# A change to a kernel

A Trainium2 kernel in raw Bass. Each change is traced through the code before it is run; then its result is given, and at the end why.

## The inputs

From the reference program:

~~~python
kernel_name = 'mk_metaformer_d2_conv_nchw128_r4_d44d09'
~~~

The reference program's inputs, by name, type and shape:

~~~text
x: float32 [8, 32, 24, 24]
L0_conv_W_trans: float32 [96, 32]
L0_ffn_gate_w: float32 [16, 32]
L0_ffn_gate_b: float32 [16]
L0_ffn_weight1: float32 [16, 33, 128]
L0_ffn_weight2: float32 [16, 129, 32]
L1_conv_Wconv: float32 [32, 32]
L1_conv_bconv: float32 [32]
L1_conv_Wa: float32 [81, 81]
L1_conv_ba: float32 [81]
L1_conv_Wb: float32 [81, 81]
L1_conv_bb: float32 [81]
L1_conv_Wc: float32 [81, 81]
L1_conv_bc: float32 [81]
L1_ffn_ffn_w1: float32 [33, 19, 32, 128]
L1_ffn_ffn_b1: float32 [33, 19, 128]
L1_ffn_ffn_w2: float32 [33, 19, 128, 32]
L1_ffn_ffn_b2: float32 [33, 19, 32]
L1_ffn_wq: float32 [33, 19, 32, 32]
L1_ffn_wk: float32 [33, 19, 32, 32]
L1_ffn_wv: float32 [33, 19, 32, 32]
L1_ffn_wo: float32 [33, 19, 32, 32]
L1_ffn_attn_mask: bool [33, 19]
L1_ffn_ffn_mask: bool [33, 19]
~~~

## The kernel

This version passes the check below. Parts that the changes do not touch are left out, as marked.

~~~python
from contextlib import ExitStack
import concourse.bass as bass
import numpy as np
from concourse import mybir
B, C, HH, WW = 8, 32, 24, 24
S = HH * WW
P = 128
TB = P // C
T = B // TB
HS = S // 2
HEADS, HD, NBR = 4, C // 4, 9
PW = WW + 2
QS = S // 4
TRI = 3
E_, H1, K_ = 16, 128, 8
SC_, NCH = 96, S // 96
FULL, TAIL = S // P, S % P
R, NP = 9, 3
R2, NPT = R * R, NP * NP
RV = HH // NP
V2 = RV * RV
BAND = NP * V2
GRP = P // NPT
NGRP = -(-B * C // GRP)
GW = GRP * NPT
ALL = NGRP - 1
END = B * C - ALL * GRP
GW_END = END * NPT
GV, GV_END = GW + V2, GW_END + V2
NB_, NOPS = 33, 19
MWORDS = -(-NB_ * NOPS // 4)
NONE = 4 * 1000
INV = 1.0 / R
_COLS = [("idn", P), ("cen", P), ("mean", T * 32), ("heads", T * P), ("hsum", T * 32), ("own", B), ("blk", GV), ("blk_end", GV_END),
# ... lines 35 to 39 left out
NCST = _o
# ... lines 41 to 43 left out
    def put(name, a):
        t[:a.shape[0], OFF[name][0]:OFF[name][0] + a.shape[1]] = a
# ... lines 46 to 71 left out
def row_table():
    return 4 * np.arange(NB_ * NOPS, dtype=np.float32)[None, :]
def metaformer(nc, x, L0_conv_W_trans, L0_ffn_gate_w, L0_ffn_gate_b, L0_ffn_weight1, L0_ffn_weight2,
# ... lines 75 to 78 left out
    ALU, ACT, AX = mybir.AluOpType, mybir.ActivationFunctionType, mybir.AxisListType
    ctx = ExitStack()
    with ctx:
        def sb(name, shape, dt=f32):
            return ctx.enter_context(nc.sbuf_tensor(name, shape, dt))
        def sem(name):
            return ctx.enter_context(nc.semaphore(name))
        cst = sb("cst", [P, NCST])
        def con(name, rows=P, first=0):
            return cst[first:first + rows, OFF[name][0]:OFF[name][1]]
        idn = con("idn")
        prods = sb("prods", [P, T, NBR + 1, S])
        x_in = prods[:, :, NBR, :]
        xs = [None] + [sb(f"x{i}", [P, T, S]) for i in (1, 2, 3)]
        sq = sb("sq", [P, T, S])
        xc = sb("xc", [P, T, S])
        std = sb("std", [P, QS])
        rstd = sb("rstd", [P, QS])
        y = sb("y", [P, T, S])
        q_sb = sb("q_sb", [P, T, S])
        kpad = sb("kpad", [P, T, HH + 2, PW])
        vpad = sb("vpad", [P, T, HH + 2, PW])
        w_nat = sb("w_nat", [96, C])
        gw_nat = sb("gw_nat", [E_, C])
        wc_nat = sb("wc_nat", [C, C])
        qkv_bd = sb("qkv_bd", [P, 3, P])
        gate_bd = sb("gate_bd", [P, T, P])
        conv_bd = sb("conv_bd", [P, P])
        att = sb("att", [P, NBR, QS])
        attn = sb("attn", [P, NBR, QS])
        smax2 = sb("smax2", [P, 2, QS])
        smax = sb("smax", [P, QS])
        srec = sb("srec", [P, QS])
        gb = sb("gb", [P, 1])
        logit = sb("logit", [P, S])
# ... lines 114 to 140 left out
        uT = prods[:, 0, 0:7, :].rearrange("k n s -> k (n s)")
        gram = sb("gram", [GW, NGRP, GV])
        yvT = prods[0:V2, 1, 4:8, :].rearrange("k n s -> k (n s)")
        h = sb("h", [P, T, S])
        x3b = sb("x3b", [P, T, S])
        fw1 = sb("fw1", [P, H1])
        fw2 = sb("fw2", [H1, C])
        fb1 = sb("fb1", [H1, 1])
        fb2 = sb("fb2", [P, 1])
        fb2_row = sb("fb2_row", [1, C])
        one = sb("one", [1, 1])
        tok_h = sb("tok_h", [H1, 1])
        token = sb("token", [1, C])
        relu_h = prods[:, 0, 0:B, :]
        tab = sb("tab", [1, 1])
        eps5 = sb("eps5", [P, 1])
        eps6 = sb("eps6", [P, 1])
        mask32 = sb("mask32", [1, 2, MWORDS], i32)
        mask8 = mask32[:, :, :].bitcast(u8)
        maskf = sb("maskf", [1, 2, NB_ * NOPS])
        both = sb("both", [1, NB_ * NOPS])
        anyf = sb("anyf", [1, NB_ * NOPS])
        rowc = sb("rowc", [1, NB_ * NOPS])
        code = sb("code", [1, NB_, NOPS])
        rmax = sb("rmax", [1, 8])
        ridx = sb("ridx", [1, 8], u32)
        x2_row = sb("x2_row", [1, C])
        cand = sb("cand", [1, NB_])
        late = sb("late", [1, NB_])
        nextf = sb("nextf", [1, 1])
        ctrl = sb("ctrl", [1, 1], i32)
# ... lines 172 to 178 left out
        prow = prods[0:SC_, 0, 1, :]
        arow = prods[0:SC_, 0, 2, :]
        rsum = sb("rsum", [SC_, 1])
        rrec = sb("rrec", [SC_, 1])
        aT = q_sb[0:SC_, 1, :].rearrange("k (c q) -> k c q", c=NCH)
        oT = prods[0:C, 0, 3, :]
        aw = sb("aw", [C, 4, C])
        PS = ctx.enter_context(nc.psum_tensor("PS", [P, 8, 512], f32))
        x_ld = [sem(f"x_ld{i}") for i in range(3)]
        c0_in, c1_in, c2_in, gb_ld, w_ld, wconv_ld, ew_ld, mask_ld, out_st = (
            sem(n) for n in ("c0_in", "c1_in", "c2_in", "gb_ld", "w_ld", "wconv_ld", "ew_ld", "mask_ld", "out_st"))
        border0, sq_set, eps_set, bd_zero, xT_ones, code_st = (
            sem(n) for n in ("border0", "sq_set", "eps_set", "bd_zero", "xT_ones", "code_st"))
        wT_done, wT_copied, mab_done, mab_copied = (
            sem(n) for n in ("wT_done", "wT_copied", "mab_done", "mab_copied"))
        xc_rdy, xc_copied, sq_rdy, var_rdy, std_rdy, rstd_rdy, rwide_rdy, y_rdy = (
            sem(n) for n in ("xc_rdy", "xc_copied", "sq_rdy", "var_rdy", "std_rdy", "rstd_rdy", "rwide_rdy", "y_rdy"))
        qkv_done, qkv_rdy, prod_rdy, gprod_rdy, score_rdy, smax_rdy, sdiff_rdy, sexp_rdy, ssum_rdy = (
            sem(n) for n in ("qkv_done", "qkv_rdy", "prod_rdy", "gprod_rdy", "score_rdy", "smax_rdy", "sdiff_rdy", "sexp_rdy",
                             "ssum_rdy"))
        srec_rdy, norm_dve, norm_pool, spread_rdy, tap_rdy, padd_rdy, vadd_rdy = (
            sem(n) for n in ("srec_rdy", "norm_dve", "norm_pool", "spread_rdy", "tap_rdy", "padd_rdy", "vadd_rdy"))
        x1_part, x1_half, x1_rdy, x2_rdy, x3_rdy = (
            sem(n) for n in ("x1_part", "x1_half", "x1_rdy", "x2_rdy", "x3_rdy"))
        logit_done, logit_rdy, yT_done, yT_rdy, top_rdy, ntop_rdy, rest_rdy, share_rdy, prob_rdy, prec_rdy = (
            sem(n) for n in ("logit_done", "logit_rdy", "yT_done", "yT_rdy", "top_rdy", "ntop_rdy", "rest_rdy",
                             "share_rdy", "prob_rdy", "prec_rdy"))
        pick_rdy, pickT_done, pickT_rdy, pool_done, pool_dve, pool_act, hid_done, hid_rdy = (
            sem(n) for n in ("pick_rdy", "pickT_done", "pickT_rdy", "pool_done", "pool_dve", "pool_act", "hid_done",
                             "hid_rdy"))
        eo_done, eobd_rdy, scat_done, ewc_sum, ewc_rdy, scat_copied = (
            sem(n) for n in ("eo_done", "eobd_rdy", "scat_done", "ewc_sum", "ewc_rdy", "scat_copied"))
        pT_done, xT_rdy, u_done, u_rdy, gram_done, gram_rdy, cval_rdy, yv_done, yv_rdy, back_done = (
            sem(n) for n in ("pT_done", "xT_rdy", "u_done", "u_rdy", "gram_done", "gram_rdy", "cval_rdy", "yv_done",
                             "yv_rdy", "back_done"))
        late_rdy, next_rdy, h_upd, row_done, ctl_step, ctrl_rdy, fw_ld, aw_ld = (
            sem(n) for n in ("late_rdy", "next_rdy", "h_upd", "row_done", "ctl_step", "ctrl_rdy", "fw_ld", "aw_ld"))
        fw1_ld, fb1_ld, fb2_ld, x3b_rdy, fw_free, z_done, fin_rdy = (
            sem(n) for n in ("fw1_ld", "fb1_ld", "fb2_ld", "x3b_rdy", "fw_free", "z_done", "fin_rdy"))
        f1_done, relu_act, relu_dve, tok1_done, tok_relu, tok_done, tok_rdy, pool_steps = (
            sem(n) for n in ("f1_done", "relu_act", "relu_dve", "tok1_done", "tok_relu", "tok_done", "tok_rdy",
                             "pool_steps"))
        wc_rep = sem("wc_rep")
        tail_rdy, bc_ld, bc_set = (sem(n) for n in ("tail_rdy", "bc_ld", "bc_set"))
        row2_done, row2_rdy, row3_rdy = (sem(n) for n in ("row2_done", "row2_rdy", "row3_rdy"))
        waited, wide_first = sem("waited"), sem("wide_first")
        at_pe, at_dve, at_act = (sem(n) for n in ("at_pe", "at_dve", "at_act"))
        def half(t, first=0, step=2):
            return PS[:, first + step * t:first + step * t + 2, 0:HS]
        def quarters(a, t):
            return a[:, t, 0:S].rearrange("p (q s) -> p q s", q=4)
        def wide(i, t):
            if i == 3:
                return PS[:, VB[i] + 2 * t:VB[i] + 2 * t + 2, 0:HS].rearrange("p b (q s) -> p b q s", q=2)
            return PS[:, VB[i]:VB[i] + 4, t * QS:(t + 1) * QS]
        def wide_out(i, t, q):
            if i == 3:
                return PS[:, VB[i] + 2 * t + q // 2, (q % 2) * QS:(q % 2 + 1) * QS]
            return PS[:, VB[i] + q, t * QS:(t + 1) * QS]
        def wide_of(i, a, t):
            if i == 3:
                return a[:, t, 0:S].rearrange("p (b q s) -> p b q s", b=2, q=2)
            return quarters(a, t)
        def band_of(t, q):
            return cst[32 * q:32 * q + 32, OFF["heads"][0] + P * t:OFF["heads"][0] + P * (t + 1)]
        XB, VB = ((0, 2), (2, 0), (0, 6), (0, 2)), (4, 4, 2, 4)
        def cut(a, t):
            return a[:, t, 0:S].rearrange("p (g s) -> p g s", g=2)
        def patches(a, i):
            return a.rearrange("p (r i c j) -> p i j r c", r=RV, i=NP, c=RV)[:, i, :, :, :]
        def band(first, i):
            return PS[:, first + i // 2, (i % 2) * BAND:(i % 2 + 1) * BAND].rearrange("p (j r c) -> p j r c", j=NP, r=RV)
        def piece(i, t, g):
            return PS[:, XB[i][t] + g, 0:HS], slice(g * HS, (g + 1) * HS)
        def rows_of(a, i):
            return a.rearrange("p q (r i c j) -> p i q r c j", r=2, i=NP, c=RV)[:, i, :, :, :, :]
        def rows24(a):
            return a.rearrange("p g (r c) -> p g r c", c=WW)
        def inner(a, t):
            return a[:, t, 1:1 + HH, 1:1 + WW].rearrange("p (g r) c -> p g r c", g=2)
        QKV = [(0, 0, 0), (1, 0, 2), (0, 1, 4), (1, 1, 6), (2, 0, 0), (2, 1, 4)]
        Q_BANK = 0
        SCORE = (2, 3, 6)
        WT, WG = HS, HS + 96
        RING = ((0, 1), (4, 5), (6, 7))
        SUM_BANK = 7
        NDVE = 6
        GROUPS = T * NBR // TRI
        def ring(p):
            return RING[p % len(RING)]
        def taps(a, t, q, dy):
            v = a[:, t, 6 * q + dy:6 * q + dy + 6, 0:WW]
            return bass.AP(v.tensor, v.offset, [v.ap[0], [1, TRI], [PW, 6], [1, WW]])
        QUADS = [(g, min(4, NGRP - g)) for g in range(0, NGRP, 4)]
        GRAM_BANK = [2, 4, 6, 2, 4]
        YV_BANK = [0, 1, 6, 7, 2]
        BACK_BANK = [0, 4]
        MAB_BANK = [6, 7, 5, 0, 1]
        PICK_BANK = (7, 2)
        PROB_BANK = 2
        HID_BANK, EOUT_BANK = 4, 5
        SLOT = (0, 4)
        Z_BANK = (0, 6)
        WIDE_ORDER = ([(t, q) for t in range(T) for q in range(4)],
                      [(0, 0), (0, 2), (1, 1), (1, 3), (0, 1), (0, 3), (1, 0), (1, 2)])
        TOK = (4, 0)
        NHALF = 2 * T
        PAIRS = -(-NPT // 2)
        APE_I, ADVE_I, AACT_I = 3, 7, 1
        APE_B, ADVE_B, AACT_B = 2 + NCH * APE_I, 3 + NCH * ADVE_I, NCH * AACT_I
        FW_DMAS = 16 * 2
        ADVE_R = 1 + B * ADVE_B
        def pool_src(j, e):
            a = PS[j * C:(j + 1) * C, 3, e * B + j:e * B + j + 1]
            return bass.AP(a.tensor, a.offset, [a.ap[0], [TB * B, TB], [P + TB, T]])
        def pool_dst(j, e):
            a = pool_bd[e * C:(e + 1) * C, :, :].rearrange("c g (e t b) -> c e b g t", e=TB, t=T)
            return a[:, e, j, :, :]
        def gate_cols(j):
            a = gate_bd[j * C:(j + 1) * C, 0, j:j + 1]
            return bass.AP(a.tensor, a.offset, [a.ap[0], [P + TB, T], [B, E_]])
        def hid_cells():
            a = hid_x[:, 0, 0:B]
            return bass.AP(a.tensor, a.offset, [a.ap[0], [TB * 32, TB], [32 + B, TB], [1, B]])
        def flat2(a):
            return a.rearrange("p (g s) -> p g s", g=2)
        x_sem = (None, x1_rdy, x2_rdy, x3_rdy)
        y_sem = (y_rdy, y_rdy, y_rdy, h_upd)
        def pair(i):
            return min(2, NPT - 2 * i)
        def runs(a, i):
            return a[:, 0:ALL * GW].rearrange("k (g q) -> k g q", q=GW)[:, :, 2 * i * GRP:(2 * i + pair(i)) * GRP]
        def u_runs(i):
            return uT[:, 0:ALL * GV].rearrange("k (g q) -> k g q", q=GV)[:, :, 2 * i * GRP:(2 * i + pair(i)) * GRP]
        def gram_cells(k, n):
            return PS[0:GW, GRAM_BANK[k]:GRAM_BANK[k] + n // 2, 0:2 * GV].rearrange("p b (g c) -> p b g c", g=2)
        def by_patch(a, i):
            return a[:, 0:ALL * GW].rearrange("k (g p j) -> k p g j", g=ALL, p=NPT)[:, 2 * i:2 * i + pair(i), :, :]
        def gw_of(g):
            return GW if g < NGRP - 1 else GW_END
        def wait_for(eng, signal, value):
            eng.wait_ge(signal, value)
            if not isinstance(value, int):
                eng.sem_inc(waited, 1)
        def band_add(vec, t, i):
            px = slice(i * BAND, (i + 1) * BAND)
            return vec.tensor_tensor(patches(y[:, t, :], i), xs[3][:, t, px].rearrange("p (j r c) -> p j r c", j=NP, r=RV),
                                     h[:, t, px].rearrange("p (j r c) -> p j r c", j=NP, r=RV), ALU.add)
        def final_add(vec, t):
            for i in range(NP):
                last = band_add(vec, t, i)
            last.then_inc(fin_rdy, 1)
        block = ctx.enter_context(nc.Block())
        @block.sync
        def _(sp):
            for g in range(2):
                sp.dma_start(cut(x_in, 0)[:, g, :], x[0:TB].rearrange("b c h w -> (b c) (h w)")[:, g * HS:(g + 1) * HS]).then_inc(x_ld[g], 16)
            sp.dma_start(w_nat[:, :], L0_conv_W_trans).then_inc(w_ld, 16)
            sp.dma_start(gw_nat[:, :], L0_ffn_gate_w).then_inc(w_ld, 16)
            sp.dma_start(wc_nat[:, :], L1_conv_Wconv).then_inc(w_ld, 16)
            sp.dma_start(cst[:, OFF["mean"][0]:OFF["hsum"][0]], consts[:, OFF["mean"][0]:OFF["hsum"][0]]).then_inc(c1_in, 16)
            sp.dma_start(cst[:, OFF["hsum"][0]:], consts[:, OFF["hsum"][0]:]).then_inc(c2_in, 16)
            sp.dma_start(gb[:, :], L0_ffn_gate_b.rearrange("(e o) -> e o", o=1).to_broadcast([E_, B]).unsqueeze(2)).then_inc(gb_ld, 16)
            sp.dma_start(mask32[0:1, 0, :], L1_ffn_attn_mask).then_inc(mask_ld, 16)
            sp.dma_start(mask32[0:1, 1, :], L1_ffn_ffn_mask).then_inc(mask_ld, 16)
            sp.dma_start(rowc[:, :], row_codes).then_inc(mask_ld, 16)
            for i, (w, b) in enumerate(((L1_conv_Wa, L1_conv_ba), (L1_conv_Wb, L1_conv_bb), (L1_conv_Wc, L1_conv_bc))):
                dst = (wa, wb, wc)[i]
                sp.dma_start(dst[:, 0:V2].rearrange("o (r c) -> o r c", r=RV),
                             w.rearrange("o (r c) -> o r c", r=R)[:, 0:RV, 0:RV]).then_inc(wconv_ld, 16)
                sp.dma_start(dst[:, V2:V2 + 1], b.rearrange("(p o) -> p o", o=1)).then_inc(wconv_ld, 16)
            sp.dma_start(bc_all[:, :], L1_conv_bconv.partition_broadcast(P)).then_inc(bc_ld, 16)
            for e in range(TB):
                sp.dma_start(ew1[e * C:(e + 1) * C, :, :],
                             L0_ffn_weight1[e::TB, 0:C, :].rearrange("g c h -> c g h")).then_inc(ew_ld, 16)
            sp.dma_start(eb1[:, :], L0_ffn_weight1[:, C, :]).then_inc(ew_ld, 16)
            sp.dma_start(ew2[:, :, 0, :], L0_ffn_weight2[:, 0:H1, :].rearrange("e h c -> h e c")).then_inc(ew_ld, 16)
            sp.dma_start(eb2[:, 0, :], L0_ffn_weight2[:, H1, :]).then_inc(ew_ld, 16)
            steps, cr, row_no = (sp.alloc_register(n) for n in ("sp_steps", "sp_code", "sp_row"))
            sp.reg_mov(steps, 0)
            sp.wait_ge(border0, 1)
            sp.wait_ge(ctrl_rdy, 1)
            sp.reg_load(cr, ctrl[0:1, 0:1])
            with sp.While(lambda: sp.snap(cr) < NONE):
                c_ = sp.snap(cr, min_val=0, max_val=4 * NB_ * NOPS - 1)
                sp.reg_mov(row_no, c_ >> 2)
                rw = sp.snap(row_no, min_val=0, max_val=NB_ * NOPS - 1)
                def of_step(w):
                    if len(w.shape) == 4:
                        return w.rearrange("b o c d -> (b o) c d")[bass.ds(rw, 1), :, :].rearrange("o c d -> (o c) d")
                    return w.rearrange("b o c -> (b o) c")[bass.ds(rw, 1), :].rearrange("o c -> c o")
                with sp.If((c_ & 2) > 0):
                    for i, w in enumerate((L1_ffn_wq, L1_ffn_wk, L1_ffn_wv, L1_ffn_wo)):
                        sp.dma_start(aw[:, i, :], of_step(w)).then_inc(aw_ld, 16)
                with sp.If((c_ & 1) > 0):
                    wait_for(sp, fw_free, sp.snap(steps, min_val=0, max_val=NB_) + 1)
                    sp.dma_start(fw1[:, :],
                                 of_step(L1_ffn_ffn_w1).unsqueeze(0).to_broadcast([TB, C, H1])).then_inc(fw1_ld, 16)
                    sp.dma_start(fb1[:, :], of_step(L1_ffn_ffn_b1)).then_inc(fb1_ld, 16)
                    sp.dma_start(fw2[:, :], of_step(L1_ffn_ffn_w2)).then_inc(fw_ld, 16)
                    sp.dma_start(fb2_row[:, :], of_step(L1_ffn_ffn_b2).rearrange("c o -> o c")).then_inc(fw_ld, 16)
                    sp.dma_start(fb2[:, :], of_step(L1_ffn_ffn_b2).unsqueeze(0).to_broadcast([TB, C, 1])).then_inc(fb2_ld, 16)
                sp.reg_add(steps, steps, 1)
                wait_for(sp, ctrl_rdy, sp.snap(steps) + 1)
                sp.reg_load(cr, ctrl[0:1, 0:1])
            done = T * sp.snap(steps, min_val=0, max_val=NB_)
            for t in range(T):
                wait_for(sp, fin_rdy, done + t + 1)
                sp.dma_start(out[t * TB:(t + 1) * TB].rearrange("b c h w -> (b c) (h w)"), y[:, t, :]).then_inc(out_st, 16)
            sp.wait_ge(out_st, 16 * T)
        @block.gpsimd
        def _(pool):
            nc.gpsimd.memset(sq[:, 0, 0:HS], 0.0).then_inc(sq_set, 1)
            nc.gpsimd.memset(eps6[:, :], 1e-6)
            nc.gpsimd.memset(tab[:, :], 0.0)
            nc.gpsimd.memset(eps5[:, :], 1e-5).then_inc(eps_set, 1)
            nc.gpsimd.memset(qkv_bd[:, :, :], 0.0)
            nc.gpsimd.memset(gate_bd[:, :, :], 0.0)
            nc.gpsimd.memset(conv_bd[:, :], 0.0).then_inc(bd_zero, 1)
            nc.gpsimd.memset(kpad[:, :, :, :], 0.0)
            nc.gpsimd.memset(pool_bd[:, :, :], 0.0)
            nc.gpsimd.memset(hid_x[:, :, :], 0.0)
            nc.gpsimd.memset(one[:, :], 1.0)
            nc.gpsimd.memset(late[:, :], 0.0)
            nc.gpsimd.memset(vpad[:, :, :, :], 0.0).then_inc(border0, 1)
            pool.wait_ge(border0, 1)
            nc.gpsimd.memset(mab[:, :], 0.0)
            nc.gpsimd.memset(wcT[:, :], 0.0).then_inc(xT_ones, 1)
            pool.wait_ge(xT_ones, 1)
            nc.gpsimd.memset(xT[V2:P, :], 0.0).then_inc(xT_ones, 1)
# ... lines 409 to 419 left out
            for m in (1, 2):
                ns = slice(m * TRI, (m + 1) * TRI)
                nc.gpsimd.tensor_tensor(attn[:, ns, :], att[:, ns, :], srec[:, :].unsqueeze(1).to_broadcast([P, TRI, QS]),
                                        ALU.mult).then_inc(norm_pool, 1)
            def tap(n):
                return prods[:, n // NBR, n % NBR, :]
            def into(a, b):
                return nc.gpsimd.tensor_tensor(tap(a), tap(a), tap(b), ALU.add).then_inc(padd_rdy, 1)
# ... lines 428 to 454 left out
            def x2_sum():
                pool.wait_ge(x1_half, 1)
                pool.wait_ge(x1_rdy, 1)
                for t in range(T):
                    pool.wait_ge(scat_copied, t + 1)
                    for i in range(NP):
                        px = xs[2][:, t, i * BAND:(i + 1) * BAND].rearrange("p (j r c) -> p j r c", j=NP, r=RV)
                        last = nc.gpsimd.tensor_tensor(px, patches(h[:, t, :], i), patches(xs[1][:, t, :], i), ALU.add)
                    last.then_inc(x2_rdy, 1)
# ... lines 464 to 490 left out
        def _(pe):
            def keep_clock(n, bank, width=HS):
                for i in range(n):
                    nc.tensor.matmul(PS[:, bank, 0:width], sq[:, 0, 0:P], sq[:, 0, 0:width], start=True, stop=True)
            def centre(i, src, t):
                for g in range(2):
                    pe.wait_ge(*((x_ld[(g, 2)[t]], 16) if i == 0 else (x_sem[i], t + 1)))
                    nc.tensor.matmul(PS[:, XB[i][t] + g, 0:HS], con("cen"), cut(src, t)[:, g, :],
                                     start=True, stop=True).then_inc(xc_rdy, 1)
            def variances(i):
                mean = con("mean").rearrange("p (t m) -> p t m", t=T)
                for t in range(T):
                    for q in range(4):
                        if q % 2 == 0:
                            pe.wait_ge(sq_rdy, 2 * (T * i + t) + q // 2 + 1)
                        last = nc.tensor.matmul(PS[32 * q:32 * q + 32, VB[i], 0:QS], mean[:, t, :], sq[:, t, q * QS:(q + 1) * QS],
                                                start=(t == 0), stop=(t == T - 1), skip_group_check=True)
                last.then_inc(var_rdy, 1)
                if i != 2:
                    keep_clock(2, VB[i] + 1)
                    keep_clock(1, VB[i] + 1, 96)
            def widen(i):
                pe.wait_ge(rstd_rdy, i + 1)
                for k, (t, q) in enumerate(WIDE_ORDER[i == 3]):
                    if i == 3 and k == 2 * T:
# ... lines 516 to 518 left out
                    if i == 3 and k == 2 * T - 1:
                        last.then_inc(wide_first, 1)
                last.then_inc(rwide_rdy, 1)
                if i < 2:
                    pe.wait_ge(xc_copied, T * i + 1)
                    keep_clock(1, XB[i][0] + 1)
            def layernorm(i, src):
                for t in range(T):
                    centre(i, src, t)
                variances(i)
                widen(i)
# ... lines 530 to 534 left out
            pe.wait_ge(w_ld, 16 * 3)
            pe.wait_ge(xc_copied, 1)
            nc.tensor.transpose(PS[0:C, 0, WT:WT + 96], w_nat[:, :], idn[0:96, 0:96])
            nc.tensor.transpose(PS[0:C, 0, WG:WG + E_], gw_nat[:, :], idn[0:E_, 0:E_])
# ... lines 539 to 542 left out
            def qkv_product(i):
                w, t, bank = QKV[i]
                pe.wait_ge(y_rdy, t + 1)
                if i == 0:
                    pe.wait_ge(wT_copied, 2)
                if i == 1:
                    pe.wait_ge(xc_copied, T)
                if i >= 4:
                    pe.wait_ge(prod_rdy, NDVE * (i - 3))
                for g in range(2):
                    last = nc.tensor.matmul(PS[:, bank + g, 0:HS], qkv_bd[:, w, :], cut(y, t)[:, g, :], start=True, stop=True)
                last.then_inc(qkv_done, 1)
# ... lines 555 to 580 left out
            def sums(m):
                pe.wait_ge(sexp_rdy, m + 1)
                for n in range(m * TRI, (m + 1) * TRI):
                    last = nc.tensor.matmul(PS[:, SUM_BANK, 0:QS], idn, att[:, n, :], start=(n == 0), stop=(n == NBR - 1),
                                            skip_group_check=True)
                if m == NBR // TRI - 1:
                    last.then_inc(ssum_rdy, 1)
            def add_in(t, src, first=False, last=False):
                for g in range(2):
                    done = nc.tensor.matmul(PS[:, XB[1][t] + g, 0:HS], con("cen"), src[:, g * HS:(g + 1) * HS],
                                            start=first, stop=last, skip_group_check=True)
                    if last:
                        done.then_inc(xc_rdy, 1)
            def add_tap(n, last=False):
                add_in(n // NBR, prods[:, n // NBR, n % NBR, :], last=last)
            def spreads(g):
                t, m = divmod(g, NBR // TRI)
                pe.wait_ge(*((norm_dve, 1) if m == 0 else (norm_pool, m)))
                for h in range(2):
                    if g >= 2 or g + h == 2:
                        pe.wait_ge(tap_rdy, 4 * g - 2)
                    for q in (2 * h, 2 * h + 1):
                        last = nc.tensor.matmul(PS[:, ring(2 * g + h)[q % 2], 0:TRI * QS], band_of(t, q),
                                                attn[32 * q:32 * q + 32, m * TRI:(m + 1) * TRI, :], start=True, stop=True)
                    last.then_inc(spread_rdy, 1)
# ... lines 606 to 639 left out
            def preload(t):
                for g in range(2):
                    nc.tensor.matmul(PS[:, XB[2][t] + g, 0:HS], idn, cut(xc, t)[:, g, :], start=True, stop=False,
                                     skip_group_check=True)
            for t in range(T):
                pe.wait_ge(xc_copied, 2 * T)
                pe.wait_ge(y_rdy, T + t + 1)
                for g in range(2):
                    last = nc.tensor.matmul(PS[:, g, 0:HS], gate_bd[:, t, :], cut(y, t)[:, g, :],
# ... lines 649 to 678 left out
            def scatter(t, kind):
                for g in range(2):
                    last = nc.tensor.matmul(PS[:, XB[2][t] + g, 0:HS], eout_bd[:, kind, TB * t:TB * (t + 1), :].rearrange("p b c -> p (b c)"),
                                            pick[:, g * HS:(g + 1) * HS], start=(kind == 0), stop=True, skip_group_check=True)
                    if kind == 1:
                        last.then_inc(xc_rdy, 1)
                if kind == 0:
                    last.then_inc(scat_done, 1)
# ... lines 687 to 711 left out
            pe.wait_ge(eobd_rdy, 2)
            pe.wait_ge(xc_copied, 2 * T + 1)
            scatter(0, 0)
            widen(2)
            pe.wait_ge(xc_copied, 2 * T + 2)
            scatter(1, 0)
            def pixels_out(i):
                if i < T:
                    pe.wait_ge(scat_copied, i + 1)
                pe.wait_ge(y_rdy, 2 * T + T * (i + 1 if i < 2 else NP))
                for t in range(T):
                    for k in range(pair(i)):
                        p = 2 * i + k
                        last = nc.tensor.matmul(PS[V2 * k:V2 * (k + 1), i, t * P:(t + 1) * P], y[:, t, p * V2:(p + 1) * V2], conv_bd[:, :],
                                                start=True, stop=True, skip_group_check=True)
                last.then_inc(pT_done, 1)
            def mab_product(i):
                pe.wait_ge(xT_rdy, i + 1)
                n, bank = pair(i) * GRP * ALL, MAB_BANK[i]
                last = nc.tensor.matmul(PS[:, bank, 0:n], mab[:, :], runs(xT, i), start=True, stop=True)
                if i == PAIRS - 1:
                    pe.wait_ge(tail_rdy, PAIRS)
                    last = nc.tensor.matmul(PS[:, bank, n:n + GW_END], mab[:, :], xT[:, ALL * GW:], start=True, stop=True)
                last.then_inc(u_done, 1)
# ... lines 736 to 740 left out
            def gram_products(k, part=slice(0, GV)):
                g0, n = QUADS[k]
                for i in range(n):
                    w = gw_of(g0 + i)
                    cols = slice((g0 + i) * GW, (g0 + i) * GW + w)
                    lo, hi = part.start, min(part.stop, w + V2)
                    last = nc.tensor.matmul(PS[0:w, GRAM_BANK[k] + i // 2, (i % 2) * GV + lo:(i % 2) * GV + hi], xT[:, cols],
                                            uT[:, (g0 + i) * GV + lo:(g0 + i) * GV + hi], start=True, stop=True,
                                            skip_group_check=True)
                if lo == 0:
                    last.then_inc(gram_done, 1)
            def yv_quad(k):
                g0, n = QUADS[k]
                pe.wait_ge(gram_rdy, k + 1)
                for i in range(n):
                    w = gw_of(g0 + i)
                    last = nc.tensor.matmul(PS[V2 * (i % 2):V2 * (i % 2 + 1), YV_BANK[k], i // 2 * GW:i // 2 * GW + w], gram[0:w, g0 + i, w:w + V2],
                                            gram[0:w, g0 + i, 0:w], start=True, stop=True, skip_group_check=True)
                last.then_inc(yv_done, 1)
# ... lines 760 to 773 left out
            def turn_back(t):
                for p in range(NPT):
                    last = nc.tensor.transpose(PS[:, BACK_BANK[t] + p // 6, (p % 6) * V2:(p % 6 + 1) * V2],
                                               yv3[:, p, t * P:(t + 1) * P], idn[0:V2, 0:V2])
                last.then_inc(back_done, 1)
# ... lines 779 to 786 left out
            def first_token(h_, bank):
                nc.tensor.transpose(PS[0:1, bank, 0:C], h_[0:C, 0, 0:1], idn[0:C, 0:C]).then_inc(row_done, 1)
# ... lines 789 to 811 left out
            def second(t, nf):
                wait_for(pe, relu_act, nf * NHALF + 3 + t)
                wait_for(pe, relu_dve, nf * NHALF + 2 + 2 * t)
                for i in range(NP):
                    for j in range(TB):
                        last = nc.tensor.matmul(PS[j * C:(j + 1) * C, Z_BANK[t] + i // 2, (i % 2) * BAND:(i % 2 + 1) * BAND], fw2[:, :],
                                                relu_h[:, t * TB + j, i * BAND:(i + 1) * BAND], start=True, stop=True,
                                                skip_group_check=True)
                    if i > 0:
                        last.then_inc(z_done, 1)
# ... lines 822 to 824 left out
            keep_clock(1, 1)
            pe.wait_ge(xc_copied, 4 * T)
            with pe.While(lambda: pe.snap(cr) < NONE):
                c_ = pe.snap(cr, min_val=0, max_val=4 * NB_ * NOPS - 1)
# ... lines 829 to 888 left out
        def _(act):
            act.dma_start(cst[:, 0:OFF["mean"][0]], consts[:, 0:OFF["mean"][0]]).then_inc(c0_in, 16)
            act.dma_start(x_in[:, 1, :], x[TB:B].rearrange("b c h w -> (b c) (h w)")).then_inc(x_ld[2], 16)
            def layernorm(i, eps):
                def squares(t):
                    for g in range(2):
                        act.wait_ge(xc_rdy, 2 * (T * i + t) + g + 1)
                        src, px = piece(i, t, g)
                        nc.scalar.activation(sq[:, t, px], src, ACT.Square).then_inc(sq_rdy, 1)
                def keep(t):
                    nc.scalar.copy(cut(xc, t), half(0, XB[i][t])).then_inc(xc_copied, 1)
                squares(0)
                keep(0)
                squares(1)
                act.wait_ge(var_rdy, i + 1)
                nc.scalar.activation(std[:, :], PS[:, VB[i], 0:QS], ACT.Sqrt, bias=eps[:, :]).then_inc(std_rdy, 1)
                keep(1)
            def load_table(f):
                nc.scalar.activation(tab[:, :], tab[:, :], f)
            act.wait_ge(eps_set, 1)
            load_table(ACT.Sqrt)
            layernorm(0, eps6)
            load_table(ACT.Exp)
            act.wait_ge(border0, 1)
            def qkv_out(i):
                w, t, bank = QKV[i]
                act.wait_ge(qkv_done, i + 1)
                src = PS[:, bank:bank + 2, 0:HS]
                if w == 0:
                    nc.scalar.copy(cut(q_sb, t), src).then_inc(qkv_rdy, 1)
                else:
                    nc.scalar.copy(inner((kpad, vpad)[w - 1], t), rows24(src)).then_inc(qkv_rdy, 1)
            for i in range(5):
                qkv_out(i)
            act.wait_ge(mab_done, 1)
            act.wait_ge(xT_ones, 2)
            nc.scalar.copy(mab[0:V2 + 1, 0:V2 + 1], PS[0:V2 + 1, 7, 0:V2 + 1])
            nc.scalar.copy(wcT[0:V2 + 1, :].rearrange("k (r c) -> k r c", r=RV),
                           PS[0:V2 + 1, 7, P:P + R2].rearrange("k (r c) -> k r c", r=R)[:, 0:RV, 0:RV]).then_inc(mab_copied, 1)
            for m in range(NBR // TRI):
                act.wait_ge(sdiff_rdy, m + 1)
                nc.scalar.activation(att[:, m * TRI:(m + 1) * TRI, :], att[:, m * TRI:(m + 1) * TRI, :], ACT.Exp,
                                     scale=HD ** -0.5).then_inc(sexp_rdy, 1)
            qkv_out(5)
            load_table(ACT.Sqrt)
            layernorm(1, eps5)
            load_table(ACT.Exp)
            act.wait_ge(gb_ld, 16)
            for g in range(2):
                act.wait_ge(logit_done, g + 1)
                nc.scalar.activation(logit[:, g * HS:(g + 1) * HS], PS[:, g, 0:HS], ACT.Identity,
                                     bias=gb[:, :]).then_inc(logit_rdy, 1)
            act.wait_ge(ntop_rdy, 1)
            nc.scalar.activation(half(0, PROB_BANK), flat2(logit[:, :]), ACT.Exp, bias=ntop[:, :],
                                 accum_out=psum_[:, :]).then_inc(prob_rdy, 1)
            act.wait_ge(prec_rdy, 1)
            nc.scalar.activation(share[:, :], idn, ACT.Copy, scale=prec[:, :]).then_inc(share_rdy, 1)
            for c in range(0, FULL + 1, 2):
                act.wait_ge(yT_done, c // 2 + 1)
                n, w = (2, P) if c < FULL else (1, TAIL)
                nc.scalar.copy(yT[0:w, c:c + n, :, :].rearrange("k c t p -> k (c t p)"), PS[0:w, 4 + c // 2, 0:n * T * P]).then_inc(yT_rdy, 1)
            load_table(ACT.Gelu)
            act.wait_ge(x1_half, 1)
            act.wait_ge(x1_rdy, 1)
            act.wait_ge(mab_copied, 1)
            nc.scalar.copy(uT[:, 0:ALL * GV].rearrange("k (g q) -> k g q", q=GV)[:, :, GW:GV],
                           wcT[:, :].unsqueeze(1).to_broadcast([P, ALL, V2]))
            nc.scalar.copy(uT[:, ALL * GV + GW_END:ALL * GV + GV_END], wcT[:, :]).then_inc(wc_rep, 1)
            act.wait_ge(pool_done, 1)
            act.wait_ge(border0, 1)
            for j in (2, 3):
                for e in range(TB):
                    last = nc.scalar.copy(pool_dst(j, e), pool_src(j, e))
            last.then_inc(pool_act, 1)
            act.wait_ge(hid_done, 1)
            nc.scalar.activation(hid_cells(), PS[:, HID_BANK, 0:P].rearrange("p (g e b) -> p g e b", g=TB, e=TB), ACT.Gelu).then_inc(hid_rdy, 1)
            load_table(ACT.Sqrt)
            layernorm(2, eps6)
            for t in range(T):
                act.wait_ge(scat_done, t + 1)
                nc.scalar.copy(cut(h, t), half(0, XB[2][t])).then_inc(scat_copied, 1)
            act.wait_ge(x1_half, 1)
            act.wait_ge(x1_rdy, 1)
            for i in range(PAIRS):
                act.wait_ge(u_done, i + 1)
                n, bank = pair(i) * GRP * ALL, MAB_BANK[i]
                last = nc.scalar.copy(u_runs(i), PS[:, bank, 0:n].rearrange("k (g q) -> k g q", g=ALL))
                if i == PAIRS - 1:
                    last = nc.scalar.copy(uT[:, ALL * GV:ALL * GV + GW_END], PS[:, bank, n:n + GW_END])
                last.then_inc(u_rdy, 1)
            def by_group(first, n):
                a = yvT[:, first:first + GRP]
                return bass.AP(a.tensor, a.offset, [a.ap[0], [2 * GRP, n], [B * C, NPT], [1, GRP]])
            def yv_copy(k):
                g0, n = QUADS[k]
                act.wait_ge(yv_done, k + 1)
                full = n if g0 + n < NGRP else n - 1
                yv4 = yvT[:, :].rearrange("k (p b) -> k p b", p=NPT)
                for r in range(2):
                    first = (g0 + r) * GRP
                    last = nc.scalar.copy(by_group(first, full // 2), PS[V2 * r:V2 * (r + 1), YV_BANK[k], 0:full // 2 * GW]
                                          .rearrange("k (g p j) -> k g p j", g=full // 2, p=NPT))
                if full < n:
                    last = nc.scalar.copy(yv4[:, :, ALL * GRP:], PS[0:V2, YV_BANK[k], GW:GW + GW_END].rearrange("k (p j) -> k p j", p=NPT))
                last.then_inc(yv_rdy, 1)
# ... lines 994 to 1001 left out
            with act.While(lambda: act.snap(cr) < NONE):
                c_ = act.snap(cr, min_val=0, max_val=4 * NB_ * NOPS - 1)
                with act.If((c_ & 2) > 0):
                    na = act.snap(runs_a, min_val=0, max_val=NB_)
                    with act.Fori(0, B) as b:
                        with act.Fori(0, NCH) as i:
                            wait_for(act, at_dve, na * ADVE_R + 1 + b * ADVE_B + 2 + i * ADVE_I + 3)
                            nc.scalar.activation(prow[:, :].rearrange("p (g s) -> p g s", g=2), PS[0:SC_, 0:2, 0:HS], ACT.Exp,
                                                 scale=C ** -0.5, bias=nmax[:, 1:2], accum_out=rsum[:, :]).then_inc(at_act, 1)
                    act.reg_add(runs_a, runs_a, 1)
                with act.If((c_ & 1) > 0):
                    nf = act.snap(runs_f, min_val=0, max_val=NB_)
                    load_table(ACT.Relu)
                    wait_for(act, fb2_ld, nf * 16 + 16)
                    for t in range(T):
                        nc.scalar.activation(x3b[:, t, :], xs[3][:, t, :], ACT.Identity, bias=fb2[:, :]).then_inc(x3b_rdy, 1)
                    wait_for(act, fb1_ld, nf * 16 + 16)
                    bank, col = TOK
                    wait_for(act, tok1_done, nf + 1)
                    nc.scalar.activation(tok_h[:, :], PS[:, bank, col:col + 1], ACT.Relu, bias=fb1[:, :]).then_inc(tok_relu, 1)
                    wait_for(act, tok_done, nf + 1)
                    nc.scalar.copy(token[:, :], PS[0:1, bank, col:col + C]).then_inc(tok_rdy, 1)
                    for k in range(NHALF):
                        t, g = divmod(k, 2)
                        wait_for(act, f1_done, nf * NHALF + k + 1)
                        nc.scalar.activation(relu_h[:, t * TB:t * TB + 2, g * HS:(g + 1) * HS], half(0, SLOT[k % 2]),
                                             ACT.Relu, bias=fb1[:, :]).then_inc(relu_act, 1)
                    for t in range(T):
                        wait_for(act, fin_rdy, T + T * act.snap(steps, min_val=0, max_val=NB_) + t + 1)
                        nc.scalar.activation(h[:, t, 0:2 * BAND], PS[:, Z_BANK[t], 0:2 * BAND], ACT.Identity, bias=fb2[:, :])
                        nc.scalar.activation(h[:, t, 2 * BAND:S], PS[:, Z_BANK[t] + 1, 0:BAND], ACT.Identity,
                                             bias=fb2[:, :]).then_inc(h_upd, 1)
                    act.reg_add(runs_f, runs_f, 1)
                act.reg_add(steps, steps, 1)
                wait_for(act, ctrl_rdy, act.snap(steps, min_val=1, max_val=NB_) + 1)
                act.reg_load(cr, ctrl[0:1, 0:1])
        @block.vector
        def _(dve):
            dve.wait_ge(bd_zero, 1)
            dve.wait_ge(wT_done, 1)
            for j in range(TB):
                rows = slice(j * C, (j + 1) * C)
                last = nc.vector.tensor_copy(qkv_bd[rows, :, j * C:(j + 1) * C], PS[0:C, 0, WT:WT + 96].rearrange("p (s o) -> p s o", s=3))
            last.then_inc(wT_copied, 1)
            def layernorm(i, dst, between=None):
                dve.wait_ge(std_rdy, i + 1)
                nc.vector.reciprocal(rstd[:, :], std[:, :]).then_inc(rstd_rdy, 1)
                if i == 0:
                    for j in range(TB):
                        rows = slice(j * C, (j + 1) * C)
                        nc.vector.tensor_copy(gate_cols(j), PS[0:C, 0, WG:WG + E_].unsqueeze(1).to_broadcast([C, T, E_]))
                        last = nc.vector.tensor_copy(conv_bd[rows, j * C:(j + 1) * C], PS[0:C, 0, WG + E_:WG + E_ + C])
                    last.then_inc(wT_copied, 1)
                if between:
                    between()
                dve.wait_ge(rwide_rdy, i + 1)
                if i == 2:
                    dve.wait_ge(xc_copied, T * i + T)
                    for b in range(NP):
                        if b == NP - 1:
                            copy_turned(0)
                        for t in range(T):
                            nc.vector.tensor_tensor(y[:, t, b * BAND:(b + 1) * BAND].rearrange("p (j q r c) -> p q r c j", j=NP, q=4, c=RV),
                                                    rows_of(wide(i, t), b), rows_of(quarters(xc, t), b), ALU.mult).then_inc(y_rdy, 1)
                    return
                for t in range(T):
                    dve.wait_ge(xc_copied, T * i + t + 1)
                    nc.vector.tensor_tensor(wide_of(i, dst, t), wide(i, t), wide_of(i, xc, t), ALU.mult).then_inc(y_sem[i], 1)
            layernorm(0, y)
# ... lines 1071 to 1079 left out
            dve.wait_ge(score_rdy, 2)
            nc.vector.tensor_reduce(smax2[:, 0, :], PS[:, SCORE[0]:SCORE[0] + 2, 0:TRI * QS].rearrange("p b (m s) -> p s b m", s=QS), AX.XY, ALU.max)
            dve.wait_ge(score_rdy, 3)
            nc.vector.tensor_reduce(smax2[:, 1, :], PS[:, SCORE[2], 0:TRI * QS].rearrange("p (m s) -> p s m", s=QS), AX.X,
                                    ALU.max).then_inc(smax_rdy, 1)
            dve.wait_ge(smax_rdy, 1)
            nc.vector.tensor_tensor(smax[:, :], smax2[:, 0, :], smax2[:, 1, :], ALU.max).then_inc(smax_rdy, 1)
            dve.wait_ge(smax_rdy, 2)
            part = [P, TRI, QS]
            for m in range(NBR // TRI):
                nc.vector.tensor_tensor(att[:, m * TRI:(m + 1) * TRI, :], PS[:, SCORE[m], 0:TRI * QS].rearrange("p (m s) -> p m s", s=QS),
                                        smax[:, :].unsqueeze(1).to_broadcast(part), ALU.subtract).then_inc(sdiff_rdy, 1)
            dve.wait_ge(ew_ld, 16 * 7)
# ... lines 1093 to 1098 left out
            dve.wait_ge(ssum_rdy, 1)
            nc.vector.reciprocal(srec[:, :], PS[:, SUM_BANK, 0:QS]).then_inc(srec_rdy, 1)
            dve.wait_ge(srec_rdy, 1)
            nc.vector.tensor_tensor(attn[:, 0:TRI, :], att[:, 0:TRI, :], srec[:, :].unsqueeze(1).to_broadcast(part),
                                    ALU.mult).then_inc(norm_dve, 1)
            for g in range(GROUPS):
# ... lines 1105 to 1107 left out
                for q in range(4):
                    if q % 2 == 0:
                        dve.wait_ge(spread_rdy, 2 * g + q // 2 + 1)
                    nc.vector.tensor_tensor(
                        prods[:, t, m * TRI:(m + 1) * TRI, q * QS:(q + 1) * QS].rearrange("p n (r c) -> p n r c", c=WW),
                        PS[:, ring(2 * g + q // 2)[q % 2], 0:TRI * QS].rearrange("p (n r c) -> p n r c", n=TRI, c=WW),
                        taps(vpad, t, q, m), ALU.mult).then_inc(tap_rdy, 1)
# ... lines 1115 to 1123 left out
            dve.wait_ge(prob_rdy, 1)
            nc.vector.reciprocal(prec[:, :], psum_[:, :]).then_inc(prec_rdy, 1)
            for g in range(2):
                cells = slice(g * HS, (g + 1) * HS)
# ... lines 1128 to 1178 left out
            CTL = 3
# ... lines 1180 to 1183 left out
                def between(k):
                    if k in after:
                        after[k]()
# ... lines 1187 to 1202 left out
            def strike_out(n):
                wait_for(dve, next_rdy, n + 1)
                nc.vector.tensor_scalar(late[:, :], con("istep", 1), nextf[:, :], float(NONE), ALU.is_le, ALU.mult).then_inc(late_rdy, 1)
# ... lines 1206 to 1221 left out
            def relu(k, nf):
                t, g = divmod(k, 2)
                wait_for(dve, f1_done, nf * NHALF + k + 1)
                nc.vector.tensor_scalar(relu_h[:, t * TB + 2:t * TB + 4, g * HS:(g + 1) * HS], half(0, SLOT[k % 2] + 2),
                                        fb1[:, :], 0.0, ALU.add, ALU.max).then_inc(relu_dve, 1)
            def result(t, nf):
                wait_for(dve, x3b_rdy, nf * T + t + 1)
                for i in range(NP):
                    wait_for(dve, z_done, 2 * (nf * T + t) + (1, 1, 2)[i])
                    px = slice(i * BAND, (i + 1) * BAND)
                    last = nc.vector.tensor_tensor(patches(y[:, t, :], i), band(Z_BANK[t], i),
                                                   x3b[:, t, px].rearrange("p (j r c) -> p j r c", j=NP, r=RV), ALU.add)
                last.then_inc(fin_rdy, 1)
            with dve.While(lambda: dve.snap(cr) < NONE):
                c_ = dve.snap(cr, min_val=0, max_val=4 * NB_ * NOPS - 1)
                with dve.If((c_ & 2) > 0):
# ... lines 1238 to 1242 left out
                    with dve.Fori(0, B) as b:
# ... lines 1244 to 1251 left out
                        with dve.Fori(0, NCH) as i:
# ... lines 1253 to 1260 left out
                            wait_for(dve, at_act, (na * B + b) * AACT_B + i + 1)
                            nc.vector.reciprocal(rrec[:, :], rsum[:, :]).then_inc(at_dve, 1)
                            wait_for(dve, at_dve, di + 4)
                            nc.vector.tensor_scalar(arow[:, :], prow[:, :], rrec[:, :], None, ALU.mult).then_inc(at_dve, 1)
# ... lines 1265 to 1301 left out
def kernel(**inputs):
# ... lines 1303 to 1306 left out
    for name, a in inputs.items():
# ... lines 1308 to 1313 left out
        args[name] = nc.dram_tensor("in_" + name, a.shape, mybir.dt.from_np(a.dtype), kind="ExternalInput").ap()
    arrays["consts"] = constant_table()
    args["consts"] = nc.dram_tensor("consts", (P, NCST), mybir.dt.float32, kind="ExternalInput").ap()
    arrays["row_codes"] = row_table()
    args["row_codes"] = nc.dram_tensor("row_codes", (1, NB_ * NOPS), mybir.dt.float32, kind="ExternalInput").ap()
    args["out"] = nc.dram_tensor("result", (B, C, HH, WW), mybir.dt.float32, kind="ExternalOutput").ap()
# ... lines 1320 to 1322 left out
~~~

## The check

Each version is built for the chip and then run in the instruction-level simulator with its race detector on. The run must end, and the outputs must be finite and agree with the reference within bounds. A version can fail by a data race, a semaphore race, a deadlock, NaN or inf, wrong values, a read of memory that it has not written, or a refusal by the build. The simulator fills memory that was never written with NaN and refuses most reads of bytes that still belong to an earlier tile.

## Change 1, to the kernel above

~~~diff
--- before.py
+++ after.py
@@ -92,7 +92,7 @@
         xs = [None] + [sb(f"x{i}", [P, T, S]) for i in (1, 2, 3)]
         sq = sb("sq", [P, T, S])
         xc = sb("xc", [P, T, S])
-        std = sb("std", [P, QS])
+        vlog = sb("vlog", [P, QS])
         rstd = sb("rstd", [P, QS])
         y = sb("y", [P, T, S])
         q_sb = sb("q_sb", [P, T, S])
@@ -191,8 +191,8 @@
             sem(n) for n in ("border0", "sq_set", "eps_set", "bd_zero", "xT_ones", "code_st"))
         wT_done, wT_copied, mab_done, mab_copied = (
             sem(n) for n in ("wT_done", "wT_copied", "mab_done", "mab_copied"))
-        xc_rdy, xc_copied, sq_rdy, var_rdy, std_rdy, rstd_rdy, rwide_rdy, y_rdy = (
-            sem(n) for n in ("xc_rdy", "xc_copied", "sq_rdy", "var_rdy", "std_rdy", "rstd_rdy", "rwide_rdy", "y_rdy"))
+        xc_rdy, xc_copied, sq_rdy, var_rdy, log_rdy, rstd_rdy, rwide_rdy, y_rdy = (
+            sem(n) for n in ("xc_rdy", "xc_copied", "sq_rdy", "var_rdy", "log_rdy", "rstd_rdy", "rwide_rdy", "y_rdy"))
         qkv_done, qkv_rdy, prod_rdy, gprod_rdy, score_rdy, smax_rdy, sdiff_rdy, sexp_rdy, ssum_rdy = (
             sem(n) for n in ("qkv_done", "qkv_rdy", "prod_rdy", "gprod_rdy", "score_rdy", "smax_rdy", "sdiff_rdy", "sexp_rdy",
                              "ssum_rdy"))
@@ -901,12 +901,14 @@
                 keep(0)
                 squares(1)
                 act.wait_ge(var_rdy, i + 1)
-                nc.scalar.activation(std[:, :], PS[:, VB[i], 0:QS], ACT.Sqrt, bias=eps[:, :]).then_inc(std_rdy, 1)
+                nc.scalar.activation(vlog[:, :], PS[:, VB[i], 0:QS], ACT.Ln, bias=eps[:, :]).then_inc(log_rdy, 1)
+                act.wait_ge(log_rdy, i + 1)
+                nc.scalar.activation(rstd[:, :], vlog[:, :], ACT.Exp, scale=-0.5).then_inc(rstd_rdy, 1)
                 keep(1)
             def load_table(f):
                 nc.scalar.activation(tab[:, :], tab[:, :], f)
             act.wait_ge(eps_set, 1)
-            load_table(ACT.Sqrt)
+            load_table(ACT.Ln)
             layernorm(0, eps6)
             load_table(ACT.Exp)
             act.wait_ge(border0, 1)
@@ -930,7 +932,7 @@
                 nc.scalar.activation(att[:, m * TRI:(m + 1) * TRI, :], att[:, m * TRI:(m + 1) * TRI, :], ACT.Exp,
                                      scale=HD ** -0.5).then_inc(sexp_rdy, 1)
             qkv_out(5)
-            load_table(ACT.Sqrt)
+            load_table(ACT.Ln)
             layernorm(1, eps5)
             load_table(ACT.Exp)
             act.wait_ge(gb_ld, 16)
@@ -962,7 +964,7 @@
             last.then_inc(pool_act, 1)
             act.wait_ge(hid_done, 1)
             nc.scalar.activation(hid_cells(), PS[:, HID_BANK, 0:P].rearrange("p (g e b) -> p g e b", g=TB, e=TB), ACT.Gelu).then_inc(hid_rdy, 1)
-            load_table(ACT.Sqrt)
+            load_table(ACT.Ln)
             layernorm(2, eps6)
             for t in range(T):
                 act.wait_ge(scat_done, t + 1)
@@ -1044,8 +1046,6 @@
                 last = nc.vector.tensor_copy(qkv_bd[rows, :, j * C:(j + 1) * C], PS[0:C, 0, WT:WT + 96].rearrange("p (s o) -> p s o", s=3))
             last.then_inc(wT_copied, 1)
             def layernorm(i, dst, between=None):
-                dve.wait_ge(std_rdy, i + 1)
-                nc.vector.reciprocal(rstd[:, :], std[:, :]).then_inc(rstd_rdy, 1)
                 if i == 0:
                     for j in range(TB):
                         rows = slice(j * C, (j + 1) * C)
~~~

### Trace

1. The hunks in order.
 - Allocation: `std` [P, QS] becomes `vlog` [P, QS], with the same shape and dtype.
 - Semaphores: `std_rdy` becomes `log_rdy`.
 - ACT `layernorm`: the Sqrt of `PS[:, VB[i], 0:QS]` becomes an Ln into `vlog`, then a wait `log_rdy >= i + 1`, then an Exp with `scale=-0.5` into `rstd`, which increments `rstd_rdy`.
 - ACT table warmers: three calls `load_table(ACT.Sqrt)` become `load_table(ACT.Ln)`, before layernorm 0, 1 and 2. They touch `tab` [1, 1].
 - DVE `layernorm`: the wait on `std_rdy` and the reciprocal that wrote `rstd` are removed.

2. Space and names. One [P, 144] fp32 buffer replaces another, 576 bytes per partition each, so the total is unchanged. No printed line still uses `std`. Whether an omitted line names it cannot be seen. The name question closes on the printed code.

3. Operands of the new pair. The Ln reads PSUM bank `VB[i]` (4, 4, 2, 4 for i = 0 to 3) after `act.wait_ge(var_rdy, i + 1)`, as the Sqrt did, with the bias from `eps[:, :]`. The Exp reads and writes SBUF with an immediate scale. Both are legal on ScalarE. The variance matmuls for q = 0 to 3 fill partitions 0-31, 32-63, 64-95 and 96-127, columns 0:QS, so every byte that the Ln reads has been written.

4. Does the Exp read `vlog` before the Ln has landed? The two are neighbours on one engine, and queue order alone would not settle it. The line `act.wait_ge(log_rdy, i + 1)` does: one increment per layernorm gives 1 at i = 0, 2 at i = 1, 3 at i = 2, and 4 at i = 3 if the omitted ACT lines run a fourth. Closed.

5. Can the next Ln overwrite `vlog` under the previous Exp? The Exp of layernorm 0 raises `rstd_rdy` to 1. PE `widen(0)` waits for it, and the products that follow feed `y_rdy` and `qkv_done`. ACT waits for `qkv_done` in `qkv_out` before layernorm 1. The Exp has therefore finished before the next Ln. Closed.

6. Can ACT overwrite `rstd` while PE still reads it in `widen`? The writer used to be DVE, held by its own `rwide_rdy` wait.
 - Layernorm 0 to 1: ACT passes `qkv_done`, which follows `y_rdy`, which DVE raises after `dve.wait_ge(rwide_rdy, i + 1)`.
 - Layernorm 1 to 2: ACT waits for `x1_rdy`, which DVE raises after `rwide_rdy >= 2`.
 - A later one is also behind `var_rdy`, whose matmul comes after the previous `widen` on PE. The Trainium skill's TensorE page states that matmuls complete in program order.
 The write-after-read is closed. `rstd_rdy` still gets exactly one increment per layernorm, now from ACT.

7. What did the removed DVE wait protect? At i = 0, DVE now goes from the `qkv_bd` copies straight to `gate_cols` and `conv_bd`, which read PSUM bank 0 from column WG. ACT's `keep(0)` also reads bank 0 (`half(0, 0)` is banks 0 and 1), so a bank collision is the question. PE waits `xc_copied >= 1` before the transposes into bank 0, and DVE waits `wT_done >= 1`, so `keep(0)` is over by then. ACT next reads banks 2 and 3 (`XB[0][1]` = 2) and bank 4. PE's clock keepers after the variances use bank 5, and the one in `widen(0)` uses bank 1. The `widen` outputs use banks 4 to 7. The first QKV product into bank 0 waits for `wT_copied >= 2`. The increment of `wT_done` itself is on an omitted line, yet the earlier `qkv_bd` copy already relies on it. The destinations were zeroed before `bd_zero`, which DVE waits for. Nothing printed collides.

8. At i >= 1 the removed wait stood before `between()`. The bodies handed to it are among the omitted lines and stay undecided. The multiplications themselves still wait on `rwide_rdy` and `xc_copied`, and `rwide_rdy` follows `rstd_rdy`, hence the Ln. That part closes.

9. Values. exp(-0.5 * ln(var + eps)) equals 1 / sqrt(var + eps). With var = 0 and eps 1e-6, ln is about -13.8 and the result about 1000, which is finite and the same as before. The argument of the main Ln is positive up to rounding, since the variance is a weighted sum of squares plus eps. No fault in the formula.

10. The warmer calls are real activations: `nc.scalar.activation(tab[:, :], tab[:, :], f)`. What does `tab` hold at the first one? Pool runs `nc.gpsimd.memset(tab[:, :], 0.0)` before the `eps5` memset that raises `eps_set`, and ACT waits `eps_set >= 1`. So `tab` = 0.0 when ACT reaches `load_table(ACT.Ln)`, with no scale or bias to shift it. The output is ln(0), which is minus infinity, written to `tab` in SBUF. The former Sqrt gave sqrt(0) = 0.

11. The following trips: `load_table(ACT.Exp)` turns minus infinity into 0. The second `load_table(ACT.Ln)` again takes ln(0). The next Exp gives 0, Gelu of 0 gives 0, and the third Ln takes ln(0) once more. All three Ln warmers yield minus infinity. No printed line carries `tab` into a result, so `out` itself would stay right. The check, though, counts an infinity on the way, and this one is written to SBUF by an instruction.

12. Weighing. The synchronisation of the new pair closes on `log_rdy`, `rstd_rdy` and `var_rdy`. The unseen `between` bodies leave a small chance of a race. The ln(0) at ACT's first activation happens on every schedule, very early, before any layernorm work. The forecast is a non-finite value in `tab`; the remaining doubt is only whether a dead scratch cell is inspected.

Verdict before the run: it produces NaN or inf (chance of passing: 10 in 100).

### Result

The version produced NaN or inf.

~~~text
NonfiniteError: dt.float32@tab_set:[[1, 1], [1, 1]]_acted has 1 nonfinite elements, 100%
~~~

## Trying a fix

Steps 10 and 11 found it: the message's one nonfinite element, 100% of a [1, 1] tensor, is `tab`, where `load_table(ACT.Ln)` takes ln(0). The repair must give every warmer a positive input that no earlier warmer has rewritten.

~~~diff
--- before.py
+++ after.py
@@ -907,5 +907,5 @@
                 keep(1)
             def load_table(f):
-                nc.scalar.activation(tab[:, :], tab[:, :], f)
+                nc.scalar.activation(tab[:, :], eps5[0:1, :], f)
             act.wait_ge(eps_set, 1)
             load_table(ACT.Ln)
~~~

`eps5` holds 1e-5 once `eps_set` is raised, before the first warmer, and ln(1e-5) is about -11.5. Exp, Gelu and Relu of it are finite too, and no warmer reads `tab` any longer, so all three Ln calls close. No count or space changes. What remains is what the early stop may have hidden: the unseen `between` bodies without the removed DVE wait, and any left-out user of `tab`. Chance of passing: 80 in 100.

The patched version passed the check.

The run confirms that the warmers' input was the fault and that the rest passes this check; it was not run on a chip. The patch cures it and gives up nothing of the change; the Pool memset of `tab` is left without a printed reader. The cause's "must give every warmer a positive input" is too strong: among the printed warmers only Ln needs one. Setting `tab` to 1.0 in place would feed the printed Ln calls 1, 1 and about 0.84.

## Why change 1 failed

The check fails a version for NaN or inf, and the message shows that a value that an activation writes to a scratch cell counts. The original kernel was safe because its warmer there was `load_table(ACT.Sqrt)`, and sqrt(0) = 0.

As far as the printed code goes, only the checker objects: no printed line reads `tab` except the warmer. The Trainium skill's ScalarE activation-tables page treats a zero input as a special result of the function, not as a fault.

The trace in hindsight. The forecast was right, decided by step 10 (`tab` = 0.0 into Ln). The result settles step 12's doubt: the activation's result is inspected (`_acted` in the message), even when it goes to a dead scratch cell. The pass of the patched version shows no race from the `between` bodies that step 8 left undecided.

Step 6 is unsupported by the printed code in "`x1_rdy`, which DVE raises after `rwide_rdy >= 2`". No printed line increments `x1_rdy`, and layernorm 1 on DVE signals `y_sem[1]`, which is `y_rdy`. The gate product waits for `y_rdy` at `T + t + 1`, and ACT then waits for `logit_done`, whose increment is left out.

Step 12 overstates "before any layernorm work": PE's `centre` for i = 0 waits on `x_ld`, which nothing printed orders against the warmer. Only ACT's own layernorm, and what waits on it, is ordered after the warmer.

Step 8 rested on left-out bodies, and step 7 on the left-out `wT_done` increment.

To carry over. When a change swaps the function of a dummy activation that only warms a table, evaluate the new function at the dummy cell's initial value and at every value the chain leaves there, since this check also rejects an infinity that an activation produces for scratch memory.
